# A change to a kernel

A Trainium2 kernel in raw Bass. Each change is traced through the code before it is run; then its result is given, and at the end why.

## The inputs

The reference program's inputs, by name, type and shape:

~~~text
x: float32 [3125, 128]
src: int32 [103125]
dst: int32 [103125]
edge_attr_64: float32 [103125, 64]
L0_gnn_W1: float32 [128, 128]
L0_gnn_b1: float32 [128]
L0_gnn_W2: float32 [128, 128]
L0_gnn_b2: float32 [128]
L1_gnn_W: float32 [128, 128]
L1_gnn_att: float32 [4, 32]
L2_gnn_gamma: float32 [128]
L2_gnn_beta: float32 [128]
L2_gnn_Wl: float32 [128, 256]
L2_gnn_bl: float32 [256]
L2_gnn_Wr: float32 [128, 256]
L2_gnn_br: float32 [256]
L2_gnn_att: float32 [2, 128]
L2_gnn_res_W: float32 [128, 128]
L2_gnn_bias: float32 [128]
L3_gnn_k2f_W: float32 [64, 128]
L3_gnn_Wi: float32 [128, 128]
L3_gnn_bi: float32 [128]
L3_gnn_Wj: float32 [128, 128]
L3_gnn_bj: float32 [128]
L3_gnn_res_int_W1: float32 [3, 128, 128]
L3_gnn_res_int_b1: float32 [3, 128]
L3_gnn_res_int_W2: float32 [3, 128, 128]
L3_gnn_res_int_b2: float32 [3, 128]
L3_gnn_dense_W: float32 [128, 128]
L3_gnn_dense_b: float32 [128]
L3_gnn_u: float32 [128]
L3_gnn_res_at_W1: float32 [2, 128, 128]
L3_gnn_res_at_b1: float32 [2, 128]
L3_gnn_res_at_W2: float32 [2, 128, 128]
L3_gnn_res_at_b2: float32 [2, 128]
~~~

## The kernel

This version passes the check below. Parts that the changes do not touch are left out, as marked.

~~~python
import math
from contextlib import ExitStack
import numpy as np
import concourse.bass as bass
from concourse import mybir
ALU = mybir.AluOpType
ACT = mybir.ActivationFunctionType
AX = mybir.AxisListType
F32 = mybir.dt.float32
I32 = mybir.dt.int32
BF16 = mybir.dt.bfloat16
FP16 = mybir.dt.float16
P = 128
F = 128
WIN = 20
PARTS = 3
WROWS = WIN * PARTS
HROWS = 64
SUB = 4
TILE = P * SUB
# ... lines 21 to 28 stand in the diff
CAP = 17.0
NEAR = 2.0 ** 97
CHUNK = 512
BANKS = 8
GROUP = 24
# ... lines 34 to 44 left out
        self.t, self.slot, self.rounds = t, slot, rounds
        self.two = slot % 2
def over_tiles(eng, tiles, stages, head=1, ring=RING):
    full = tiles // ring
# ... lines 49 to 62 left out
def wait_count(eng, sem, count):
    if not isinstance(count, int) or count > 0:
        eng.wait_ge(sem, count)
class Kernel:
    def __init__(self, nc, ctx, ins, out):
        self.nc, self.ctx, self.ins, self.out = nc, ctx, ins, out
        self.n_nodes = ins["x"].shape[1] * P
        self.blocks = ins["x"].shape[1]
        self.tiles = ins["src_flat"].shape[0]
        self.last_stage = ExitStack()
    def sb(self, name, shape, dt=F32):
        return self.ctx.enter_context(self.nc.sbuf_tensor(name, shape, dt))
# ... lines 75 to 87 left out
        self.ctx, self.sems, self.pool_dma = ExitStack(), [], []
    def sem(self, name):
        s = self.ctx.enter_context(self.nc.semaphore(f"{self.name}_{name}"))
        self.sems.append(s)
        return s
# ... lines 93 to 98 left out
    def block(self):
        return self.nc.Block(f"{self.name}_{self.nc.next_id()}", no_gpsimd_drain=not self.pool_dma)
# ... lines 101 to 119 left out
def load_everything(k):
    nc, ins = k.nc, k.ins
    B, T, N = k.blocks, k.tiles, k.n_nodes
    k.bank = [k.ctx.enter_context(nc.psum_tensor(f"bank{i}", [P, CHUNK], F32)) for i in range(BANKS)]
# ... lines 124 to 126 left out
    k.fa, k.fb = k.fab[:, 0, :], k.fab[:, 1, :]
    k.acc = k.sb("acc", [P, 2, N])
    k.partial = k.sb("partial", [P, HEADS2 * T * WIN])
    k.inv_sqrt_deg_nm = k.sb("inv_sqrt_deg_nm", [P, B])
# ... lines 131 to 133 left out
    k.wide = k.sb("wide", [P, 2, N])
# ... lines 135 to 139 left out
    k.dst_f = k.sb("dst_f", [P, T * SUB])
    k.local, k.member = (k.partial[:, N + i * T * SUB:N + (i + 1) * T * SUB] for i in (4, 5))
    k.first = k.sb("first", [P, T])
    k.base = k.sb("base", [P, T])
    k.base_i = k.sb("base_i", [P, T], I32)
    k.first_i = k.base_i
    k.win_off = k.sb("win_off", [P, 1])
    k.win_step = k.sb("win_step", [P, 1])
    k.passes_i = k.sb("passes_i", [P, 1], I32)
    k.rebuild_i = k.sb("rebuild_i", [P, 1], I32)
    k.spare = k.sb("spare", [P, 1])
# ... lines 151 to 156 left out
    k.rows = k.wide[:, :, :].rearrange("p a n -> p (a n)")[:, 0:T * WIN]
    k.best = k.sb("best", [1, 2 * HEADS1])
    k.running = k.sb("running", [1, HEADS1])
    k.inverse = k.sb("inverse", [P, B * HEADS1])
    k.soft1 = Heads(k, 1, HEADS1, STRIDE1, T)
    k.soft2 = Heads(k, 2, HEADS2, STRIDE2, T)
    k.neg_raw = k.sb("neg_raw", [P, 2])
    k.neg_top = k.sb("neg_top", [P, T])
# ... lines 165 to 171 stand in the diff
    k.always = k.sb("always", [P, 1])
    k.ident = k.sb("ident", [P, P])
    k.ones = k.sb("ones", [P, P])
# ... lines 175 to 180 left out
    spare = k.wide[:, :, :].rearrange("p a n -> p (a n)")[:, 2 * N - (DEEP - RING) * SUB * 2 * F:]
# ... lines 182 to 184 left out
    k.msg = [k.sb(f"msg{i}", [P, SUB, F]) for i in range(2)]
# ... lines 186 to 193 left out
    room = k.h[:, :, :].rearrange("p b f -> p (b f)")
# ... lines 195 to 197 left out
    more = room[:, 2 * SUB * 2 * F + TILE:].bitcast(BF16)
    k.more_windows = [more[:, i * 2 * F:(i + 1) * 2 * F] for i in range(2)]
    k.more_places = more[:, 4 * F:4 * F + TILE]
    k.counts = [a[:, :, :].rearrange("p a n -> p (a n)").bitcast(FP16)[:, 0:GROUP * k.cells].rearrange(
        "p (t c) -> p t c", c=k.cells) for a in (k.wide, k.fab)]
    k.cell_hot = [k.g[i][:, :, :].rearrange("p j f -> p (j f)").bitcast(FP16)[:, 0:SUB * k.cells].rearrange(
        "p (j c) -> p j c", c=k.cells) for i in range(RING)]
    k.low_hot = [k.zact[i % 2][:, i // 2, :].bitcast(FP16)[:, 0:TILE].rearrange("p (j n) -> p j n", n=P)
                 for i in range(RING)]
    k.src_row = [k.zact[i][:, 1, :].bitcast(I32) for i in range(2)]
    k.edge_rows = [k.sb(f"edge_rows{i}", [P, TILE]) for i in range(2)]
    k.attr = [rows[:, 0:2 * P] for rows in k.edge_rows]
    k.factor = k.edge_rows[0][0:k.soft1.cells, 0:T]
    k.table1 = nc.dram_tensor("table1", [N, F], F32).ap()
# ... lines 212 to 218 stand in the diff
    k.w = {}
    loads = []
    k.sources = k.sb("sources", [P, T * SUB], I32)
    early = k.sources[:, :].bitcast(F32)
    for i, name in enumerate(("L0_gnn_W1", "L0_gnn_W2", "L0_gnn_b1", "L0_gnn_b2")):
# ... lines 224 to 241 left out
    columns = k.sb("columns", [P, 32])
# ... lines 243 to 250 left out
    for name in ("L3_gnn_res_int_b1", "L3_gnn_res_int_b2", "L3_gnn_res_at_b1", "L3_gnn_res_at_b2"):
        for l in range(ins[name].shape[0]):
            column(f"{name}{l}", ins[name][l].rearrange("(f o) -> f o", o=1))
    for name in ("L2_gnn_bl", "L2_gnn_br", "L3_gnn_bj"):
        n = ins[name].shape[0]
        weight(name, ins[name].rearrange("(o f) -> o f", o=1).to_broadcast([P, n]), [P, n])
# ... lines 257 to 267 stand in the diff
    with Stage(k, "setup") as st:
        loaded, made, flat = st.sem("loaded"), st.sem("made"), st.sem("flat")
        cast = st.sem("cast")
        with st.block() as block:
            @block.sync
            def _(sp):
                with nc.allow_non_contiguous_dma(reason="first destinations"):
                    for dst, src in edges:
                        sp.dma_start(dst[:, :], src).then_inc(loaded, 16)
                sp.wait_ge(loaded, 16 * len(edges))
            @block.gpsimd
            def _(pool):
                pool.iota(k.iota_i[:, :], pattern=[[1, k.cells]], base=0, channel_multiplier=0).then_inc(made, 1)
                pool.iota(k.iota_pi[:, :], pattern=[[0, 1]], base=0, channel_multiplier=1).then_inc(made, 1)
                one, two = k.soft1, k.soft2
# ... lines 283 to 325 left out
                for a in (one, two):
                    pool.affine_select(out=a.far[:, :], in_=a.far[:, :], compare_op=ALU.not_equal, fill=-FAR,
                                       base=-WROWS, pattern=[[0, a.cells]], channel_multiplier=1)
                    pool.affine_select(out=a.place[:, :], in_=a.place[:, :], compare_op=ALU.not_equal, fill=1.0,
                                       base=-a.stride, pattern=[[-1, WIN]], channel_multiplier=1)
# ... lines 331 to 334 left out
                pool.affine_select(out=two.own[:, :], in_=two.own[:, :], compare_op=ALU.is_ge, fill=0.0,
                                   base=STRIDE2 - 1, pattern=[[STRIDE2, HEADS2]],
                                   channel_multiplier=-1).then_inc(flat, 1)
                pool.wait_ge(flat, 3)
                pool.affine_select(out=one.place[:, :], in_=one.place[:, :], compare_op=ALU.not_equal, fill=1.0,
                                   base=-2 * STRIDE1, pattern=[[-1, WIN]], channel_multiplier=1).then_inc(flat, 1)
                pool.wait_ge(flat, 4)
                pool.affine_select(out=one.place[:, :], in_=one.place[:, :], compare_op=ALU.not_equal, fill=1.0,
                                   base=-3 * STRIDE1, pattern=[[-1, WIN]], channel_multiplier=1).then_inc(made, 1)
            @block.vector
            def _(dve):
# ... lines 346 to 348 left out
                    dve.memset(pair[HROWS:P, :], 0.0)
                for window in k.window:
                    dve.memset(window[:, :], 0.0)
# ... lines 352 to 358 stand in the diff
                dve.tensor_scalar(k.always[:, :], k.iota_p[:, :], WROWS - 0.5, None, ALU.is_gt)
                dve.tensor_scalar(k.iota_w[:, :], k.iota_p[:, :], -1.0, 1.0 / PARTS, ALU.add,
                                  ALU.mult).then_inc(cast, 1)
                dve.wait_ge(cast, 2)
                dve.tensor_scalar(k.iota_w[:, :], k.iota_w[:, :], ROUND, None, ALU.add).then_inc(cast, 1)
                dve.wait_ge(cast, 3)
                dve.tensor_scalar(k.iota_w[:, :], k.iota_w[:, :], -ROUND, None, ALU.add)
# ... lines 366 to 371 stand in the diff
    nc, T = k.nc, k.tiles
    with Stage(k, "windows") as st:
        placed, local = st.sem("placed"), st.sem("local")
        with st.block() as block:
            @block.vector
            def _(dve):
                dve.tensor_scalar(k.base[:, :], k.first[:, :], k.win_off[:, 0:1], None, ALU.add).then_inc(placed, 1)
                dve.wait_ge(placed, 1)
                dve.tensor_tensor(k.local[:, :].rearrange("p (t j) -> p t j", j=SUB),
                                  k.dst_f[:, :].rearrange("p (t j) -> p t j", j=SUB),
                                  k.base[:, :].unsqueeze(2).to_broadcast([P, T, SUB]),
                                  ALU.subtract).then_inc(local, 1)
                dve.tensor_scalar(k.base_i[:, :], k.base[:, :], 0.0, float(k.n_nodes - WIN), ALU.max, ALU.min)
                dve.tensor_scalar(k.win_off[:, :], k.win_off[:, :], k.win_step[:, 0:1], None, ALU.add)
                dve.wait_ge(local, 1)
                dve.tensor_scalar(k.member[:, :], k.local[:, :], 0.0, None, ALU.is_ge).then_inc(placed, 1)
# ... lines 388 to 390 left out
def local_blocks(k):
    cols = k.tiles * SUB
# ... lines 393 to 397 left out
        self.placed, self.local, self.limited = st.sem("placed"), st.sem("local"), st.sem("limited")
        self.turned, self.copied, self.stored = st.sem("local_turned"), st.sem("local_copied"), st.sem("local_stored")
# ... lines 400 to 410 left out
    for b, at, n in local_blocks(k):
        pe.transpose(k.bank[b][0:n, 0:P], k.local[:, at:at + n], k.ident[:, :]).then_inc(lo.turned, 1)
def copy_locals(k, act, lo):
    for b, at, n in local_blocks(k):
# ... lines 415 to 417 left out
    flat = k.local_rows.rearrange("t (j e) -> (t j) e", e=P)
    for b, at, n in local_blocks(k):
# ... lines 420 to 424 left out
    passes = ceil_div(k.n_nodes, WIN)
    place_windows(k)
    with Stage(k, "choice") as st:
        counted, summed, step = st.sem("counted"), st.sem("summed"), st.sem("step")
# ... lines 429 to 443 left out
            def _(pe):
                pe.wait_ge(counted, 1)
                pe.matmul(k.bank[0][:, 0:1], k.ones[:, :], k.small[:, 0:1], start=True,
                          stop=True).then_inc(summed, 1)
    k.passes = nc.values_load(k.passes_i[0:1, 0:1], min_val=1, max_val=passes,
                              skip_runtime_bounds_check_because="it is 1 or the number of windows")
# ... lines 450 to 455 left out
            def _(dve):
                dve.memset(k.win_off[:, :], 0.0)
# ... lines 458 to 461 left out
        ready, taken = st.sem("product_ready"), st.sem("product_taken")
        with st.block() as block:
            @block.tensor
            def _(pe):
                for c in range(count):
                    wait_count(pe, taken, c + 1 - BANKS)
                    product(pe, c, k.bank[c % BANKS]).then_inc(ready, 1)
# ... lines 469 to 474 left out
                def _(act):
                    taker(act)
            else:
                @block.vector
                def _(dve):
                    taker(dve)
def add_to_nodes(k, name, src, dst):
    def product(pe, c, bank):
        lo, hi = chunks(k.n_nodes)[c]
# ... lines 484 to 487 left out
        lo, hi = chunks(k.n_nodes)[c]
# ... lines 489 to 493 left out
        self.weight, self.bias, self.table, self.parts = weight, bias, table, parts
        self.width = weight.shape[1]
def project(k, name, src, jobs, clears=(), residual=None, late=(), fetch=()):
    J, cs = len(jobs), chunks(k.n_nodes)
    width = jobs[0].width
    per = CHUNK // width
    units = [(lo, min(lo + per, k.blocks)) for lo in range(0, k.blocks, per)]
    U, S = len(units), RING
    split = J - 1
    held = k.wide[:, :, :].rearrange("p a n -> p (a n)")
# ... lines 504 to 508 left out
    def rows(u, i):
        n = columns(u)
        kept = held[:, u * CHUNK:u * CHUNK + n] if jobs[i].table is not None else flat(u % S)[:, 0:n]
        return kept.rearrange("p (b f) -> p b f", f=width)
# ... lines 513 to 520 left out
    with Stage(k, name) as st:
        ready, taken, cut1, cut2 = st.sem("ready"), st.sem("taken"), st.sem("cut1"), st.sem("cut2")
        rounded = [st.sem(f"rounded{c}") for c in range(PARTS)]
        stored, kept = [st.sem(f"stored{i}") for i in range(S)], st.sem("kept")
        residual_ready, residual_taken, cleared = st.sem("residual_ready"), st.sem("residual_taken"), st.sem("cleared")
        fetched = st.sem("fetched")
        with st.block() as block:
# ... lines 528 to 597 left out
            def _(sp):
                def store_rows(u):
                    lo, hi = units[u]
                    for i, job in enumerate(jobs):
                        if job.table is not None:
                            sp.wait_ge(taken, u * J + i + 1)
                            sp.dma_start(job.table[lo * P:hi * P, :].rearrange("(b p) f -> p b f", p=P),
                                         rows(u, i)).then_inc(kept, 16)
                def store_pieces(u):
                    lo, hi = units[u]
                    sp.wait_ge(rounded[2], u + 1)
                    sp.dma_start(jobs[split].parts[lo * P:hi * P, :, :].rearrange("(b p) c f -> p b c f", p=P),
                                 piece(u)).then_inc(stored[u % S], 16)
# ... lines 611 to 615 left out
                    if n >= 3:
                        store_pieces(n - 3)
                wait_count(sp, kept, 16 * U * sum(job.table is not None for job in jobs))
# ... lines 619 to 625 stand in the diff
    def cut(a, g):
        return a[:, groups[g][0] * width:groups[g][1] * width]
    with Stage(k, name) as st:
        rounded, left = ([st.sem(f"rounded{c}") for c in range(PARTS)],
                         [st.sem(f"left{c}") for c in range(PARTS - 1)])
        with st.block() as block:
            @block.scalar
            def _(act):
                for g in range(G):
                    act.copy(cut(parts[0], g), cut(rows, g)).then_inc(rounded[0], 1)
                for c in range(1, PARTS):
                    for g in range(G):
                        act.wait_ge(left[c - 1], g + 1)
                        act.copy(cut(parts[c], g), cut(rest, g)).then_inc(rounded[c], 1)
            @block.vector
            def _(dve):
                for c in range(PARTS - 1):
                    for g in range(G):
                        dve.wait_ge(rounded[c], g + 1)
                        if c > 0:
# ... lines 646 to 651 stand in the diff
    by_scalar = (1, 3, 5) if relu and turned is None else (1, 4)
    mean, inverse = k.stat, k.stat2
    room = k.wide[:, 1, :]
    half_stats = room[:, 0:6 * B].rearrange("p (b s) -> p b s", s=6)
    apart, both, spread_in, var, root, offset = (room[:, (6 + i) * B:(7 + i) * B] for i in range(6))
# ... lines 657 to 660 left out
    with Stage(k, name) as st:
        counted, step, varied, rooted = st.sem("counted"), st.sem("step"), st.sem("varied"), st.sem("rooted")
        inverted, offset_ready = st.sem("inverted"), st.sem("offset_ready")
        cut, pool_normed, dve_normed, act_normed = (st.sem("cut"), st.sem("pool_normed"), st.sem("dve_normed"),
                                                    st.sem("act_normed"))
        turned_ready, taken, totalled = st.sem("turned_ready"), st.sem("taken"), st.sem("totalled")
# ... lines 667 to 759 left out
def gather(k, pool, table, g, gathers_begun, rows_loaded, t):
    pool.sem_inc(gathers_begun, 1)
    for j in range(SUB):
        mine = k.sources[:, t.t * SUB + j:t.t * SUB + j + 1]
# ... lines 764 to 766 left out
def gather_sems(st, ring=RING):
# ... lines 768 to 771 left out
def repeated(k, one_pass, rows=False):
    reset_windows(k)
    with k.nc.Fori(0, k.passes):
        if not rows:
            place_windows(k)
# ... lines 777 to 831 stand in the diff
                dve.tensor_copy(k.soft1.att[0][:, :].rearrange("p (h n) -> p h n", h=HEADS1),
                                k.att1[:, :].unsqueeze(2).to_broadcast([F, HEADS1, STRIDE1]))
                dve.wait_ge(att_turned, 1)
# ... lines 835 to 880 stand in the diff
        self.t = g * GROUP
def over_groups(eng, tiles, lags, body):
    full, rest = tiles // GROUP, tiles % GROUP
    n = full + (rest > 0)
# ... lines 885 to 897 left out
def count_cells(k):
    with Stage(k, "cells") as st:
        step = st.sem("step")
        with st.block() as block:
            @block.vector
            def _(dve):
                dve.scalar_tensor_tensor(out=k.cell, in0=k.local[:, :], scalar=1.0, in1=k.src_high,
                                         op0=ALU.add, op1=ALU.add).then_inc(step, 1)
                dve.wait_ge(step, 1)
                dve.tensor_tensor(k.cell, k.cell, k.member[:, :], ALU.mult).then_inc(step, 1)
                dve.wait_ge(step, 2)
# ... lines 909 to 917 stand in the diff
                dve.wait_ge(step, 1)
                dve.tensor_scalar(k.src_high, src_f, 1.0 / P, -(P - 1) / (2.0 * P), ALU.mult,
                                  ALU.add).then_inc(step, 1)
                dve.wait_ge(step, 2)
                dve.tensor_scalar(k.src_high, k.src_high, ROUND, None, ALU.add).then_inc(step, 1)
                dve.wait_ge(step, 3)
                dve.tensor_scalar(k.src_high, k.src_high, -ROUND, None, ALU.add).then_inc(step, 1)
# ... lines 925 to 929 left out
def cell_one_hots(k, dve, slot, t, first_low=0):
    for j in range(SUB):
        q = bass.ds(t * SUB + j, 1)
        hot = dve.tensor_scalar(k.cell_hot[slot][:, j, :], k.iota_c[:, :], k.cell[:, q], None, ALU.is_equal)
        if j >= first_low:
            hot = dve.tensor_scalar(k.low_hot[slot][:, j, :], k.iota_c[:, 0:P], k.src_low[:, q], None, ALU.is_equal)
# ... lines 936 to 938 left out
        mm = pe.matmul(bank[:, 0:k.cells], k.low_hot[slot][:, j, :], k.cell_hot[slot][:, j, :],
                       start=(j == 0), stop=(j == SUB - 1))
# ... lines 941 to 948 left out
        mm = pe.matmul(out, parts[c][:, b * P:(b + 1) * P],
                       k.counts[g.par][:, 0:g.size, b * WIN:(b + 1) * WIN],
                       start=(b == 0 and c == 0), stop=(b == k.blocks - 1 and c == PARTS - 1))
# ... lines 952 to 961 left out
    for lo in range(0, g.size, BATCH):
        n = min(BATCH, g.size - lo)
        for i, at in enumerate(window_bases(k, pool, g.t + lo, n)):
# ... lines 965 to 973 left out
            summed, kept, adds_begun, added = st.sem("summed"), st.sem("kept"), st.sem("adds_begun"), st.sem("added")
# ... lines 975 to 979 left out
                def _(dve):
                    def hots(now):
                        if now is None:
                            return
                        for i in range(now.size):
                            wait_count(dve, counted, now.t + i + 1 - RING)
                            cell_one_hots(k, dve, i % RING, now.t + i, 1).then_inc(hot_ready, 1)
                    over_groups(dve, k.tiles, (0,), hots)
                @block.gpsimd
                def _(pool):
                    def adds(now):
                        if now is not None:
                            add_windows(k, pool, kept, adds_begun, added, now)
                    over_groups(pool, k.tiles, (0,), adds)
                    pool.wait_ge(added, k.tiles)
# ... lines 995 to 1062 left out
        hot_ready, counted, evicted, stored, free = (st.sem("hot_ready"), st.sem("counted"), st.sem("evicted"),
                                                     st.sem("stored"), st.sem("free"))
        with st.block() as block:
            @block.vector
            def _(dve):
                with dve.Fori(0, k.rebuild) as t:
                    dve.wait_ge(free, t + 1)
                    cell_one_hots(k, dve, 0, t).then_inc(hot_ready, 1)
            @block.tensor
            def _(pe):
                with pe.Fori(0, k.rebuild) as t:
                    pe.wait_ge(hot_ready, t + 1)
                    cell_counts(k, pe, 0, k.bank[0]).then_inc(counted, 1)
            @block.scalar
            def _(act):
                with act.Fori(0, k.rebuild) as t:
                    act.wait_ge(counted, t + 1)
                    act.copy(k.counts[0][:, 0, :], k.bank[0][:, 0:k.cells]).then_inc(evicted, 1)
            @block.sync
            def _(sp):
                sp.sem_inc(free, 1)
                with sp.Fori(0, k.rebuild) as t:
                    sp.wait_ge(evicted, t + 1)
                    sp.dma_start(k.all_counts[bass.ds(t, 1), :, :].rearrange("t p c -> (t p) c"),
                                 k.counts[0][:, 0, :]).then_inc(stored, 16)
                    sp.wait_ge(stored, t * 16 + 16)
                    sp.sem_inc(free, 1)
# ... lines 1090 to 1095 left out
            summed, kept, adds_begun, added = st.sem("summed"), st.sem("kept"), st.sem("adds_begun"), st.sem("added")
# ... lines 1097 to 1119 left out
                def _(act):
                    def keep(now):
                        if now is not None:
                            keep_block_sums(k, act, summed, added, kept, now)
                    over_groups(act, k.tiles, (0,), keep)
                @block.gpsimd
                def _(pool):
                    def adds(now):
                        if now is not None:
                            add_windows(k, pool, kept, adds_begun, added, now)
                    over_groups(pool, k.tiles, (0,), adds)
                    pool.wait_ge(added, k.tiles)
# ... lines 1132 to 1139 left out
    for i, at in enumerate(ends):
        slot = 2 * pair.slot + i
# ... lines 1142 to 1154 left out
    last = SENT
    full = k.out.shape[0] // CHUNK
# ... lines 1157 to 1170 left out
            copied, msg_ready, same_ready = st.sem("copied"), st.sem("msg_ready"), st.sem("same_ready")
# ... lines 1172 to 1174 left out
            high_ready, rest_ready, mid_ready, low_ready = (st.sem("high_ready"), st.sem("rest_ready"),
                                                            st.sem("mid_ready"), st.sem("low_ready"))
# ... lines 1177 to 1352 left out
    repeated(k, one_pass, rows=True)
# ... lines 1354 to 1357 left out
    ring, held = (DEEP + 2, DEEP + 2) if gat else (2 * DEEP, DEEP)
# ... lines 1359 to 1361 left out
    def rows(t):
        if gat:
            return (k.g + k.more_g)[t.slot]
        both = k.g[t.slot // 2][:, :, :].rearrange("p j f -> p (j f)")
        return both[:, t.slot % 2 * TILE:(t.slot % 2 + 1) * TILE].rearrange("p (j f) -> p j f", f=F)
# ... lines 1367 to 1376 left out
        first = t.two * cells if gat else 0
# ... lines 1378 to 1404 left out
        raised_ready, turned, weight_ready = st.sem("raised_ready"), st.sem("turned"), st.sem("weight_ready")
        sums_ready, kept = st.sem("sums_ready"), st.sem("kept")
        copied, sums_turned = st.sem("copied"), st.sem("sums_turned")
        cells_ready, top_turned, top_kept, best = (st.sem("cells_ready"), st.sem("top_turned"),
                                                   st.sem("top_kept"), st.sem("best"))
        lo = Locals(st)
# ... lines 1411 to 1422 left out
            def _(pool):
                for n in range(k.tiles):
                    t = Tile(n, n % ring, n // ring)
                    wait_count(pool, sums_ready, n + 1 - ring)
                    gather(k, pool, table, rows(t), gathers_begun, rows_loaded, t)
# ... lines 1428 to 1588 left out
    flat = k.partial[:, 0:k.tiles * WIN]
    with Stage(k, "addm") as st:
        step, turned, spread, raised = st.sem("step"), st.sem("turned"), st.sem("spread"), st.sem("raised")
# ... lines 1592 to 1594 left out
        added, rows_added, rescaled = st.sem("added"), st.sem("rows_added"), st.sem("rescaled")
# ... lines 1596 to 1706 left out
    flat = k.rows[0:heads, :]
# ... lines 1708 to 1711 left out
        added, rows_added, adds_begun = st.sem("added"), st.sem("rows_added"), st.sem("adds_begun")
# ... lines 1713 to 1805 left out
    B, heads, c = k.blocks, HEADS1, F // HEADS1
    cs = chunks(k.n_nodes)
    with Stage(k, "div1") as st:
        sums_turned, step, ready, taken = st.sem("sums_turned"), st.sem("step"), st.sem("ready"), st.sem("taken")
# ... lines 1810 to 1812 left out
            def _(pool):
                for lo, hi in cs:
                    even = k.acc[:, 0, lo:hi]
                    pool.tensor_tensor(even, even, k.acc[:, 1, lo:hi], ALU.add).then_inc(joined, 1)
# ... lines 1817 to 1849 left out
def divide_gat(k):
    B, heads = k.blocks, HEADS2
    cs = chunks(k.n_nodes)
    srcs = [k.acc[:, 0, :], k.acc[:, 1, :], k.fb]
    with Stage(k, "div2") as st:
        sums_turned, step, ready = st.sem("sums_turned"), st.sem("step"), st.sem("ready")
        taken, summed = st.sem("taken"), st.sem("summed")
        with st.block() as block:
# ... lines 1858 to 1871 left out
            def _(dve):
# ... lines 1873 to 1880 left out
                for i, (lo, hi) in enumerate(cs):
                    x = k.x[:, lo // P:hi // P, :]
                    dve.wait_ge(ready, i + 1)
                    dve.tensor_tensor(x, x, k.bank[4 + i % 2][:, 0:hi - lo].rearrange("p (b f) -> p b f", f=F),
                                      ALU.add).then_inc(summed, 1)
                    for h in range(heads):
                        dve.wait_ge(summed, (heads + 1) * i + h + 1)
# ... lines 1888 to 1892 left out
                        mm.then_inc(summed, 1)
                    dve.wait_ge(summed, (heads + 1) * (i + 1))
                    dve.sem_inc(taken, 1)
def gcn_layer(k):
    nc, B, N = k.nc, k.blocks, k.n_nodes
    split_sources(k)
    count_degrees(k)
    own_rows = k.wide[:, 0, :]
# ... lines 1901 to 1907 stand in the diff
    second_convolution(k)
def first_convolution(k, parts):
    units = [(lo // P, hi // P) for lo, hi in chunks(k.n_nodes)]
    U = len(units)
    rows, room, sums = k.wide[:, 0, :], k.wide[:, 1, :], k.acc[:, 0, :]
    def columns(a, u):
# ... lines 1914 to 1918 left out
    with Stage(k, "conv1") as st:
        product_ready, shifted, scaled, turned = (st.sem("product_ready"), st.sem("shifted"), st.sem("scaled"),
                                                  st.sem("turned"))
# ... lines 1922 to 2004 left out
            def _(pe):
                for u, (lo, hi) in enumerate(units):
                    for b in range(lo, hi):
                        mm = pe.matmul(k.bank[u][:, (b - lo) * P:(b - lo + 1) * P], sums[:, b * P:(b + 1) * P],
                                       k.w["L0_gnn_W2"][:, :], start=True, stop=True)
                    mm.then_inc(product_ready, 1)
# ... lines 2011 to 2039 left out
            def _(act):
                for u, (lo, hi) in enumerate(units):
                    act.wait_ge(topped, u + 1)
                    for b in range(lo, hi):
                        m = act.activation(logits[:, b, :], logits[:, b, :], ACT.Exp, bias=top[:, b:b + 1],
                                           accum_out=total[:, b:b + 1])
                    m.then_inc(raised, 1)
# ... lines 2047 to 2066 left out
    def one_pass():
        attend(k, "add", k.soft1, k.table1, k.parts1)
        merge_additive(k)
# ... lines 2070 to 2081 left out
    def one_pass():
        attend(k, "gat", k.soft2, k.table2, k.parts2)
        merge_gat(k)
# ... lines 2085 to 2095 left out
            def _(act):
                act.preload_act_table_set("natural_log_exp_and_others")
                for c, (lo, hi) in enumerate(cs):
                    act.wait_ge(folded, c + 1)
                    act.activation(low[:, lo:hi], low[:, lo:hi], ACT.Exp).then_inc(raised, 1)
                    act.wait_ge(raised, c + 1)
                    act.activation(low[:, lo:hi], low[:, lo:hi], ACT.Ln, bias=k.half[:, 0:1],
                                   scale=0.5).then_inc(logged, 1)
            @block.tensor
            def _(pe):
                for c, (lo, hi) in enumerate(cs):
                    pe.wait_ge(soft_ready, c + 1)
                    pe.matmul(k.bank[c][:, 0:hi - lo], weight, soft[:, lo:hi], start=True,
                              stop=True).then_inc(ready, 1)
# ... lines 2110 to 2172 left out
            def _(pe):
                for n, layer, lo, hi in steps:
                    pe.wait_ge(joined, n + 1)
                    pe.matmul(k.bank[n % BANKS][:, 0:hi - lo], layer.weight, soft[:, lo:hi], start=True,
                              stop=True).then_inc(ready, 1)
            @block.gpsimd
            def _(pool):
                for n, layer, lo, hi in steps:
                    if by_pool[n]:
                        wait_count(pool, rows_ready, rows_so_far(n) - C)
                        wait_count(pool, ready, n + 1 - C)
                        pool.tensor_scalar(soft[:, lo:hi], layer.src[:, lo:hi], CAP, None,
                                           ALU.min).then_inc(pool_capped, 1)
                pool.wait_ge(pool_capped, sum(by_pool))
# ... lines 2187 to 2242 left out
            def _(pe):
                turn_locals(k, pe, places)
            @block.scalar
            def _(act):
                copy_locals(k, act, places)
            @block.vector
            def _(dve):
                place(k, dve, places)
                dve.tensor_scalar(k.spare[:, :], k.iota_p[:, :], float(k.n_nodes), None, ALU.add)
                for lo in range(0, N, k.cells):
                    hi = min(lo + k.cells, N)
                    dve.tensor_scalar(k.iota_n[:, lo:hi], k.iota_c[:, 0:hi - lo], float(lo - N // 2), None, ALU.add)
                dve.tensor_copy(k.src_f, k.sources[:, :])
                dve.tensor_scalar(k.src_c, k.sources[:, :], float(-(N // 2)), None, ALU.add)
            @block.sync
            def _(sp):
                store_locals(k, sp, places)
# ... lines 2260 to 2268 left out
            def _(sp):
                for n, table in enumerate(tables):
                    wait_count(sp, added, n - 2)
                    sp.dma_start(bufs[n % 3].rearrange("p (b f) -> p b f", f=F),
                                 table[0:k.n_nodes, :].rearrange("(b p) f -> p b f", p=P)).then_inc(loaded[n % 3], 16)
# ... lines 2274 to 2320 left out
            def _(sp):
                sp.dma_start(k.out[0:full * P, :].rearrange("(b p) f -> p b f", p=P),
                             k.x[:, 0:full, :]).then_inc(stored, 16)
                sp.dma_start(k.out[full * P:n, :], k.x[0:n - full * P, full, :]).then_inc(stored, 16)
                sp.wait_ge(stored, 32)
# ... lines 2326 to 2368 left out
~~~

## The check

Each version is built for the chip and then run in the instruction-level simulator with its race detector on. The run must end, and the outputs must be finite and agree with the reference within bounds. A version can fail by a data race, a semaphore race, a deadlock, NaN or inf, wrong values, a read of memory that it has not written, or a refusal by the build. The simulator fills memory that was never written with NaN and refuses most reads of bytes that still belong to an earlier tile.

## Change 1, to the kernel above

~~~diff
--- before.py
+++ after.py
@@ -21,8 +21,6 @@
 SENT = SUB - 1
 RING = 4
 DEEP = 6
-DIGIT = 64
-COUNT = 2 * SUB
 ROUND = 1.5 * 2 ** 23
 FAR = 2.0 ** 100
 LN2 = math.log(2.0)
@@ -165,7 +163,6 @@
     k.weight_sum = k.sb("weight_sum", [P, T])
     k.iota_i = k.wide[:, 0, 0:k.cells].bitcast(I32)
     k.iota_c = k.sb("iota_c", [P, k.cells], FP16)
-    k.iota_d = k.sb("iota_d", [P, DIGIT], BF16)
     k.iota_pi = k.sb("iota_pi", [P, 1], I32)
     k.iota_p = k.sb("iota_p", [P, 1])
     k.iota_w = k.sb("iota_w", [P, 1])
@@ -212,7 +209,6 @@
     k.table2 = nc.dram_tensor("table2", [N, 2 * F], F32).ap()
     k.parts1 = nc.dram_tensor("parts1", [N, PARTS, F], BF16).ap()
     k.parts2 = nc.dram_tensor("parts2", [N, PARTS, 2 * F], BF16).ap()
-    k.isd = nc.dram_tensor("isd", [N], F32).ap()
     k.local_rows = nc.dram_tensor("local_rows", [T, TILE], BF16).ap()
     k.sums = [nc.dram_tensor(f"sums{j}", [N + P, F], F32).ap() for j in range(SENT)]
     k.all_counts = nc.dram_tensor("counts", [T, P, k.cells], FP16).ap()
@@ -257,11 +253,12 @@
     k.att1 = k.sb("att1", [F, HEADS1])
     one, two = k.soft1, k.soft2
     k.att1_col = k.sb("att1_col", [F, 1])
-    loads.append((k.att1_col, ins["L1_gnn_att"].rearrange("h (c o) -> (h c) o", o=1)))
     k.att2_rows = k.fb[0:HEADS2, 0:F]
-    loads.append((k.att2_rows, ins["L2_gnn_att"]))
-    loads.append((k.x, ins["x"]))
     k.late_loads = loads
+    k.att_loads = [(k.att1_col, ins["L1_gnn_att"].rearrange("h (c o) -> (h c) o", o=1)),
+                   (k.att2_rows, ins["L2_gnn_att"])]
+    k.x_loaded, k.att_loaded, k.rest_loaded, k.zeroed = (
+        k.ctx.enter_context(nc.semaphore(name)) for name in ("x_loaded", "att_loaded", "rest_loaded", "sums_zeroed"))
     edges = [(k.dst_i, ins["dst_edges"]), (k.first_i, ins["dst_first"].to_broadcast([P, T])),
              (k.src_i, ins["src_edges"])]
     per_head = F // HEADS1
@@ -352,7 +349,6 @@
                 dve.wait_ge(made, 3)
                 for table in (two.place, two.own):
                     dve.tensor_copy(table[two.cells:2 * two.cells, :], table[0:two.cells, :])
-                dve.tensor_copy(k.iota_d[:, :], k.iota_i[:, 0:DIGIT])
                 dve.tensor_copy(k.iota_c[:, :], k.iota_i)
                 dve.tensor_copy(k.iota_p[:, :], k.iota_pi[:, :]).then_inc(cast, 1)
                 dve.wait_ge(cast, 1)
@@ -366,6 +362,7 @@
                 dve.wait_ge(loaded, 16 * len(edges))
                 dve.tensor_copy(k.first[:, :], k.first_i[:, :])
                 dve.tensor_copy(k.dst_f[:, :], k.dst_i[:, :]).then_inc(cast, 1)
+                dve.memset(k.inv_sqrt_deg_nm[:, :], 0.0)
                 dve.memset(k.win_off[:, :], 0.0)
                 dve.memset(k.win_step[:, :], 0.0)
 def place_windows(k):
@@ -619,7 +616,7 @@
                 wait_count(sp, fetched, 16 * len(fetch))
                 for i in range(S):
                     sp.wait_ge(stored[i], 16 * ceil_div(U - i, S))
-def split_rows(k, name, rows, rest, parts):
+def split_rows(k, name, rows, rest, parts, late=()):
     width = rows.shape[1] // k.blocks
     groups = [(b, min(b + 5, k.blocks)) for b in range(0, k.blocks, 5)]
     G = len(groups)
@@ -646,6 +643,11 @@
                             dve.wait_ge(left[c - 1], g + 1)
                         dve.tensor_tensor(cut(rest, g), cut(rows if c == 0 else rest, g), cut(parts[c], g),
                                           ALU.subtract).then_inc(left[c], 1)
+            @block.sync
+            def _(sp):
+                for landed, count in late:
+                    sp.wait_ge(landed, count)
+        st.sems.extend(landed for landed, count in late)
 def normalise(k, name, src, dst, relu=False, weigh=None, turned=None, func=None, scale=1.0, bias=0.0, total=None):
     B, cs = k.blocks, chunks(k.n_nodes)
     G = len(cs)
@@ -777,55 +779,136 @@
         one_pass()
         k.nc.all_engine_barrier()
 def count_degrees(k):
-    nc, cols, highs = k.nc, k.tiles * SUB, k.n_nodes // DIGIT
-    steps = cols // COUNT
-    high_f, work = k.wide[:, 0, 0:cols], k.wide[:, 1, 0:cols]
-    high, low = k.acc[:, 0, :].bitcast(BF16)[:, 0:cols], k.acc[:, 1, :].bitcast(BF16)[:, 0:cols]
-    found = k.h[0:highs, 0, 0:DIGIT]
-    iota_rows = k.msg[0][:, :, :].rearrange("p j f -> p (j f)").bitcast(BF16)[:, 0:DIGIT * COUNT].rearrange(
-        "p (n c) -> p n c", c=COUNT)
-    def rows(t, n, offset):
-        return k.g[t.slot][:, :, :].rearrange("p j f -> p (j f)").bitcast(BF16)[
-            :, offset:offset + COUNT * n].rearrange("p (n c) -> p n c", c=COUNT)
-    def high_rows(t):
-        return rows(t, highs, 0)
-    def low_rows(t):
-        return rows(t, DIGIT, COUNT * highs)
-    def one_hots(eng, out, digits, n, t):
-        return eng.tensor_tensor(out, digits[:, bass.ds(t.t * COUNT, COUNT)].unsqueeze(1).to_broadcast([P, n, COUNT]),
-                                 iota_rows[:, 0:n, :], ALU.is_equal)
-    with Stage(k, "deg") as st:
-        step, digits, high_ready, low_ready, counted = (st.sem("step"), st.sem("digits"), st.sem("high_ready"),
-                                                        st.sem("low_ready"), st.sem("counted"))
-        rooted, inverted, stored, spread = st.sem("rooted"), st.sem("inverted"), st.sem("stored"), st.sem("spread")
-        cleared, zeroed = st.sem("cleared"), st.sem("zeroed")
-        loaded, att_turned, att_masked = st.sem("loaded"), st.sem("att_turned"), st.sem("att_masked")
-        late = 16 * len(k.late_loads)
+    nc, T, B, W = k.nc, k.tiles, k.blocks, WIN
+    halves = [(at, min(P, T - at)) for at in range(0, T, P)]
+    items = len(halves) * W
+    held = k.acc[:, :, :].rearrange("p a n -> p (a n)").bitcast(FP16)
+    more = k.h[:, :, :].rearrange("p b f -> p (b f)").bitcast(FP16)
+    room = held.shape[1] // (T * SUB)
+    same = [(held if w < room else more)[:, w % room * T * SUB:(w % room + 1) * T * SUB] for w in range(W)]
+    spare = [k.g[i][:, :, :].rearrange("p j f -> p (j f)") for i in range(DEEP)]
+    local = spare[0].bitcast(FP16)[:, 0:T * SUB]
+    one = spare[0].bitcast(FP16)[:, T * SUB:T * SUB + 1]
+    base_of = spare[1][:, 0:len(halves)]
+    found = spare[1][:, P:P + items]
+    node, high, low = (spare[1][:, (2 + i) * P:(2 + i) * P + items] for i in range(3))
+    per_low = spare[2].bitcast(FP16).shape[1] // P
+    high_hot = spare[5].bitcast(FP16)[:, 0:items * B].rearrange("p (c n) -> p c n", n=B)
+    groups = [range(lo, min(lo + 5, W)) for lo in range(0, W, 5)]
+    based, tallied, summed = k.bank[0][:, 0:len(halves)], k.bank[1], k.bank[2][:, 0:B]
+    deg = k.inv_sqrt_deg_nm
+    def low_hot(c, n):
+        flat = spare[2 + c // per_low].bitcast(FP16)
+        return flat[0:n, c % per_low * P:(c % per_low + 1) * P]
+    def one_pass():
+        with Stage(k, "deg") as st:
+            placed, local_ready, same_ready = st.sem("placed"), st.sem("local_ready"), st.sem("same_ready")
+            turned, taken, numbered, step = st.sem("turned"), st.sem("taken"), st.sem("numbered"), st.sem("step")
+            group_tallied, copied = st.sem("group_tallied"), st.sem("copied")
+            low_ready, high_ready, added = st.sem("low_ready"), st.sem("high_ready"), st.sem("added")
+            with st.block() as block:
+                @block.vector
+                def _(dve):
+                    dve.tensor_scalar(k.base[:, :], k.first[:, :], k.win_off[:, 0:1], None,
+                                      ALU.add).then_inc(placed, 1)
+                    dve.memset(one, 1.0).then_inc(placed, 1)
+                    dve.wait_ge(placed, 1)
+                    dve.tensor_tensor(local.rearrange("p (t j) -> p t j", j=SUB),
+                                      k.dst_f[:, :].rearrange("p (t j) -> p t j", j=SUB),
+                                      k.base[:, :].unsqueeze(2).to_broadcast([P, T, SUB]),
+                                      ALU.subtract).then_inc(local_ready, 1)
+                    dve.tensor_scalar(k.win_off[:, :], k.win_off[:, :], k.win_step[:, 0:1], None, ALU.add)
+                    dve.wait_ge(local_ready, 1)
+                    for w in range(W):
+                        dve.tensor_scalar(same[w], local, float(w), None, ALU.is_equal).then_inc(same_ready, 1)
+                    dve.wait_ge(taken, 1)
+                    for i, (at, n) in enumerate(halves):
+                        dve.tensor_scalar(node[0:n, i * W:(i + 1) * W], k.iota_c[0:n, 0:W], base_of[0:n, i:i + 1], None,
+                                          ALU.add).then_inc(numbered, 1)
+                    dve.wait_ge(numbered, len(halves))
+                    for i, (at, n) in enumerate(halves):
+                        mine = slice(i * W, (i + 1) * W)
+                        dve.tensor_scalar(high[0:n, mine], node[0:n, mine], 1.0 / P, -(P - 1) / (2.0 * P), ALU.mult,
+                                          ALU.add).then_inc(step, 1)
+                    dve.wait_ge(step, len(halves))
+                    for i, (at, n) in enumerate(halves):
+                        mine = slice(i * W, (i + 1) * W)
+                        dve.tensor_scalar(high[0:n, mine], high[0:n, mine], ROUND, None, ALU.add).then_inc(step, 1)
+                    dve.wait_ge(step, 2 * len(halves))
+                    for i, (at, n) in enumerate(halves):
+                        mine = slice(i * W, (i + 1) * W)
+                        dve.tensor_scalar(high[0:n, mine], high[0:n, mine], -ROUND, None, ALU.add).then_inc(step, 1)
+                    dve.wait_ge(step, 3 * len(halves))
+                    for i, (at, n) in enumerate(halves):
+                        mine = slice(i * W, (i + 1) * W)
+                        dve.scalar_tensor_tensor(out=low[0:n, mine], in0=high[0:n, mine], scalar=-float(P),
+                                                 in1=node[0:n, mine], op0=ALU.mult, op1=ALU.add).then_inc(step, 1)
+                    dve.wait_ge(step, 4 * len(halves))
+                    for i, (at, n) in enumerate(halves):
+                        for c in range(i * W, (i + 1) * W):
+                            hot = dve.tensor_scalar(low_hot(c, n), k.iota_c[0:n, 0:P], low[0:n, c:c + 1], None,
+                                                    ALU.is_equal)
+                    hot.then_inc(low_ready, 1)
+                    for g, group in enumerate(groups):
+                        dve.wait_ge(copied, len(halves) * (g + 1))
+                        for i, (at, n) in enumerate(halves):
+                            for w in group:
+                                c = i * W + w
+                                hot = dve.tensor_scalar(high_hot[0:n, c, :], k.iota_c[0:n, 0:B], high[0:n, c:c + 1],
+                                                        found[0:n, c:c + 1], ALU.is_equal, ALU.mult)
+                        hot.then_inc(high_ready, 1)
+                    dve.wait_ge(added, 1)
+                    dve.tensor_tensor(deg[:, :], deg[:, :], summed, ALU.add)
+                @block.tensor
+                def _(pe):
+                    pe.wait_ge(placed, 1)
+                    for i, (at, n) in enumerate(halves):
+                        mm = pe.matmul(based[0:n, i:i + 1], k.base[0:1, at:at + n], k.ones[0:1, 0:1], start=True,
+                                       stop=True)
+                    mm.then_inc(turned, 1)
+                    pe.wait_ge(placed, 2)
+                    for group in groups:
+                        for w in group:
+                            pe.wait_ge(same_ready, w + 1)
+                            edges = same[w].rearrange("p (t j) -> p t j", j=SUB)
+                            for i, (at, n) in enumerate(halves):
+                                for j in range(SUB):
+                                    mm = pe.matmul(tallied[0:n, i * W + w:i * W + w + 1], edges[:, at:at + n, j], one,
+                                                   start=j == 0, stop=j == SUB - 1)
+                        mm.then_inc(group_tallied, 1)
+                    pe.wait_ge(low_ready, 1)
+                    done = 0
+                    for g, group in enumerate(groups):
+                        pe.wait_ge(high_ready, g + 1)
+                        for i, (at, n) in enumerate(halves):
+                            for w in group:
+                                c = i * W + w
+                                done += 1
+                                mm = pe.matmul(summed, low_hot(c, n), high_hot[0:n, c, :], start=done == 1,
+                                               stop=done == items)
+                    mm.then_inc(added, 1)
+                @block.scalar
+                def _(act):
+                    act.wait_ge(turned, 1)
+                    for i, (at, n) in enumerate(halves):
+                        last = act.copy(base_of[0:n, i:i + 1], based[0:n, i:i + 1])
+                    last.then_inc(taken, 1)
+                    for g, group in enumerate(groups):
+                        act.wait_ge(group_tallied, g + 1)
+                        for i, (at, n) in enumerate(halves):
+                            mine = slice(i * W + group.start, i * W + group.stop)
+                            act.copy(found[0:n, mine], tallied[0:n, mine]).then_inc(copied, 1)
+    with nc.Fori(0, k.passes):
+        one_pass()
+        nc.all_engine_barrier()
+    with Stage(k, "roots") as st:
+        rooted, att_turned, att_masked = st.sem("rooted"), st.sem("att_turned"), st.sem("att_masked")
         with st.block() as block:
-            @block.gpsimd
-            def _(pool):
-                pool.memset(k.fa[:, :], 0.0).then_inc(cleared, 1)
             @block.vector
             def _(dve):
-                dve.tensor_scalar(work, k.dst_f[:, :], 1.0 / DIGIT, -(DIGIT - 1) / (2.0 * DIGIT), ALU.mult,
-                                  ALU.add).then_inc(step, 1)
-                dve.wait_ge(step, 1)
-                dve.tensor_scalar(work, work, ROUND, None, ALU.add).then_inc(step, 1)
-                dve.wait_ge(step, 2)
-                dve.tensor_scalar(high_f, work, -ROUND, None, ALU.add).then_inc(step, 1)
-                dve.wait_ge(step, 3)
-                dve.tensor_copy(iota_rows, k.iota_d[:, :].unsqueeze(2).to_broadcast([P, DIGIT, COUNT])).then_inc(
-                    digits, 1)
-                dve.tensor_copy(high, high_f).then_inc(digits, 1)
-                dve.scalar_tensor_tensor(out=low, in0=high_f, scalar=-float(DIGIT), in1=k.dst_f[:, :],
-                                         op0=ALU.mult, op1=ALU.add).then_inc(digits, 1)
-                dve.wait_ge(digits, 3)
-                def both(t):
-                    wait_count(dve, counted, t.t + 1 - RING)
-                    one_hots(dve, high_rows(t), high, highs, t).then_inc(high_ready, 1)
-                    one_hots(dve, low_rows(t), low, DIGIT, t).then_inc(low_ready, 1)
-                over_tiles(dve, steps, [(0, both)])
-                dve.wait_ge(loaded, late)
+                dve.wait_ge(rooted, 1)
+                dve.reciprocal(deg[:, :], deg[:, :])
+                dve.wait_ge(k.att_loaded, 16 * len(k.att_loads))
                 dve.tensor_scalar(k.att1[:, :], k.head_mask[:, :], k.att1_col[:, 0:1], None,
                                   ALU.mult).then_inc(att_masked, 1)
                 dve.wait_ge(att_masked, 1)
@@ -835,46 +918,18 @@
                 for h in range(HEADS2):
                     dve.tensor_copy(k.soft2.att[h][:, h * STRIDE2:h * STRIDE2 + WIN],
                                     k.bank[1][:, h:h + 1].to_broadcast([F, WIN]))
-                dve.wait_ge(rooted, 1)
-                dve.reciprocal(found, found).then_inc(inverted, 1)
             @block.tensor
             def _(pe):
-                def counts(t):
-                    pe.wait_ge(high_ready, t.t + 1)
-                    pe.wait_ge(low_ready, t.t + 1)
-                    for c in range(COUNT):
-                        first = isinstance(t.t, int) and t.t == 0 and c == 0
-                        mm = pe.matmul(k.bank[0][0:highs, 0:DIGIT], high_rows(t)[:, :, c], low_rows(t)[:, :, c],
-                                       start=first, stop=c == COUNT - 1, skip_group_check=True)
-                    mm.then_inc(counted, 1)
-                over_tiles(pe, steps, [(0, counts)])
-                pe.wait_ge(loaded, late)
+                pe.wait_ge(k.att_loaded, 16 * len(k.att_loads))
                 pe.transpose(k.bank[1][:, 0:HEADS2], k.att2_rows[:, :],
                              k.ident[0:HEADS2, 0:HEADS2]).then_inc(att_turned, 1)
             @block.scalar
             def _(act):
-                act.wait_ge(counted, steps)
-                act.activation(found, k.bank[0][0:highs, 0:DIGIT], ACT.Sqrt, bias=k.ones[0:highs, 0:1],
-                               scale=1.0).then_inc(rooted, 1)
+                act.activation(deg[:, :], deg[:, :], ACT.Sqrt, bias=k.ones[:, 0:1], scale=1.0).then_inc(rooted, 1)
             @block.sync
             def _(sp):
-                with nc.allow_non_contiguous_dma(reason="bias and attention columns"):
-                    for dst, src in k.late_loads:
-                        full = dst[:, :, :] if len(dst.shape) == 3 else dst[:, :]
-                        sp.dma_start(full, src).then_inc(loaded, 16)
-                sp.wait_ge(cleared, 1)
-                for table in k.sums:
-                    sp.dma_start(table[0:k.n_nodes, :].rearrange("(b p) f -> p b f", p=P),
-                                 k.fa[:, :].rearrange("p (b f) -> p b f", f=F)).then_inc(zeroed, 16)
-                    sp.dma_start(table[k.n_nodes:k.n_nodes + P, :], k.fa[:, 0:F]).then_inc(zeroed, 16)
-                sp.wait_ge(inverted, 1)
-                sp.dma_start(k.isd.rearrange("(h l) -> h l", l=DIGIT), found).then_inc(stored, 16)
-                sp.wait_ge(stored, 16)
-                with nc.allow_non_contiguous_dma(reason="one number per node"):
-                    sp.dma_start(k.inv_sqrt_deg_nm[:, :], k.isd.rearrange("(b p) -> p b", p=P)).then_inc(spread, 16)
-                sp.wait_ge(loaded, late)
-                sp.wait_ge(spread, 16)
-                sp.wait_ge(zeroed, 32 * SENT)
+                sp.wait_ge(k.x_loaded, 16)
+        st.sems.extend([k.x_loaded, k.att_loaded])
 class Group:
     def __init__(self, g, pair, par, size):
         self.g, self.pair, self.par, self.size = g, pair, par, size
@@ -909,9 +964,26 @@
                 dve.tensor_scalar(k.cell, k.cell, -1.0, None, ALU.add)
 def split_sources(k):
     with Stage(k, "digits") as st:
-        step = st.sem("step")
+        step, cleared = st.sem("step"), st.sem("cleared")
         src_f = k.cell
+        zeros = k.edge_rows[0][:, 0:F]
         with st.block() as block:
+            @block.gpsimd
+            def _(pool):
+                pool.memset(zeros, 0.0).then_inc(cleared, 1)
+            @block.sync
+            def _(sp):
+                sp.dma_start(k.x[:, :, :], k.ins["x"]).then_inc(k.x_loaded, 16)
+                with k.nc.allow_non_contiguous_dma(reason="bias and attention columns"):
+                    for dst, src in k.att_loads:
+                        sp.dma_start(dst[:, :], src).then_inc(k.att_loaded, 16)
+                    for dst, src in k.late_loads:
+                        sp.dma_start(dst[:, :], src).then_inc(k.rest_loaded, 16)
+                sp.wait_ge(cleared, 1)
+                for table in k.sums:
+                    sp.dma_start(table[0:k.n_nodes, :].rearrange("(b p) f -> p b f", p=P),
+                                 zeros.unsqueeze(1).to_broadcast([P, k.blocks, F])).then_inc(k.zeroed, 16)
+                    sp.dma_start(table[k.n_nodes:k.n_nodes + P, :], zeros).then_inc(k.zeroed, 16)
             @block.vector
             def _(dve):
                 dve.tensor_copy(src_f, k.src_i).then_inc(step, 1)
@@ -1901,7 +1973,8 @@
     own = own_rows.rearrange("p (b f) -> p b f", f=F)
     normalise(k, "n0", k.x, own, relu=True, weigh=k.inv_sqrt_deg_nm, turned=k.acc[:, 0, :])
     parts = node_parts(k)
-    split_rows(k, "parts0", own_rows, k.wide[:, 1, :], parts)
+    split_rows(k, "parts0", own_rows, k.wide[:, 1, :], parts,
+               late=[(k.rest_loaded, 16 * len(k.late_loads)), (k.zeroed, 32 * SENT)])
     build_counts(k, parts)
     first_convolution(k, parts)
     sum_counted(k, parts)
~~~

### Trace

1. The diff, hunk by hunk:
   - Constants and allocations: `DIGIT`, `COUNT`, `k.iota_d` and `k.isd` go.
   - Loads: `k.x` and the two attention loads leave `late_loads`. Four semaphores are taken in `k.ctx`: `x_loaded`, `att_loaded`, `rest_loaded`, `zeroed`.
   - Setup: the `iota_d` copy goes, and a memset of `k.inv_sqrt_deg_nm` arrives.
   - `split_rows`: gains `late`, a sync body and `st.sems.extend`.
   - `count_degrees`: rewritten as stage "deg" inside `Fori(0, k.passes)`, using `acc`, `h`, `g[0..5]` and banks 0, 1 and 2; then stage "roots" with bank 1.
   - `split_sources`: starts every late DMA and zeroes the sums tables from `edge_rows[0][:, 0:F]`.
   - `gcn_layer`: passes `late` to "parts0".

2. Removed names. `iota_d`, `DIGIT`, `COUNT` and `isd` are used in printed code only by removed lines. `inv_sqrt_deg_nm` is still written, now by memset, the deg add, Sqrt and reciprocal. This closes on the printed lines.

3. Early loads. `k.x` is issued in "digits" and awaited by `sp.wait_ge(k.x_loaded, 16)` in "roots", before n0 reads it. `att_loads` has 2 entries, so both the DVE and the PE wait for 32, the full count. The rest are awaited at 16*len in "parts0", and `zeroed` at 32 * 3 = 96 for 6 DMAs. The Trainium skill (DMA page) says only the full count shows that data has landed, and every wait here is for the full total. Does any of these destinations hold `k.src_i`, which the DVE reads in the same stage? The lines placing `src_i` are left out, so nothing is concluded.

4. Does anything need the late weights before "parts0"? The deg and roots stages read `first`, `dst_f`, `iota_c`, `ones`, `ident`, `att1_col`, `att2_rows` and `head_mask`. The attention operands have their own wait. The first printed use of an L0 weight is `k.w["L0_gnn_W2"]` in `second_convolution`, after "parts0". The body of normalise is mostly left out. `zeros` is not rewritten by printed code before 96 is reached.

5. Semaphore clears. `st.sems.extend([k.x_loaded, k.att_loaded])` comes after the block whose engines awaited the final values, so no increment is outstanding when they are cleared. The same holds for `rest_loaded` and `zeroed`. How Stage clears its list is left out. With `late=()` the sync body emits nothing.

6. Scratch extents. `g[i]` is 1024 fp32, or 2048 fp16, judging by `SUB * 2 * F`. `per_low` = 16, so `spare[2..4]` hold 48 one-hots. With two halves there are 40 items, the last at c=39, slot 2+2=4, position 7. `high_hot` needs 40*B fp16, 1000 for B=25. `node`, `high` and `low` start at 256, 384 and 512 in `spare[1]` and are 40 wide, disjoint from `found` at 128..167. `same[w]` takes `room` windows in `acc` and the rest in `h`. Whether 20 fit depends on T and B, which are not printed.

7. Arithmetic. `based` takes row 0 of `k.base` by a K=1 matmul, giving base[t] on partition t. `node` = base + w. `high` = round(node/128 - 127/256), the floor, as in the `src_high` lines. `low` = node - 128*high. The product `summed[low, high]` is node-major [p, b], as `deg` expects. Counts are at most 512 per tile, exact in fp16. A node at or past N gets high >= B and matches no column. Large local values may round in fp16 but do not become 0..19. Sqrt(deg + 1) and then reciprocal give the old result.

8. Passes. `win_off` starts at 0 from setup, and `place_windows` adds `win_step` = 0. Each deg pass adds the step, and `repeated` resets before later use. `k.base_i`, `k.local` and `k.member` are untouched. Whether the omitted "choice" lines leave `win_off` at zero is not visible.

9. DVE hazards in deg. `base` is awaited through placed 1 before the subtraction. `local_ready` precedes `same`. `numbered` and the four `step` waits (2, 4, 6, 8) cover node → high → high → high → low → one-hot. Is placed 1 certain to mean base, when the memset also increments it? Both are DVE instructions on a strict FIFO, so the first increment belongs to base. The wait for 2 covers `one`.

10. PSUM accumulation flags in bank 1. Every column's four matmuls are adjacent, with `start=j == 0`. The next column's start clears bits over the bank but keeps data, and the finished columns are never accumulated again. Numerically sound. In bank 2, start is given only at done=1 and stop at 40, and DVE reads after `added`.

11. Who touches bank 1, and when? PE, trip g=0: waits same_ready 1..5, writes columns 0..4 and 20..24 of `tallied`, then `mm.then_inc(group_tallied, 1)`. ACT, trip g=0: `act.wait_ge(group_tallied, 1)`, then `act.copy(found[0:n, mine], tallied[0:n, mine])`, reading columns 0..4 and then 20..24. PE, trip g=1: its only wait is `pe.wait_ge(same_ready, w + 1)` for w=5, satisfied by the DVE; it then writes column 5 of the same `k.bank[1]`. Is there a PE wait on `copied`? The only `copied` wait is in the DVE body. PE next waits for `low_ready`, after all four tally groups.

12. Could another edge order them? `same_ready` is raised by the DVE loop, which runs all 20 windows before `taken` and never waits for ACT's copies. So ACT's group-0 read and PE's group-1 write are unordered. Middle trip g=2 has the same shape: ACT reads columns 5..9 while PE writes from 10. At the last trip, g=3, PE has finished bank 1, so only that read is clean. Columns are disjoint, but the Trainium skill's PSUM page says TensorE writing and ScalarE reading one bank and quadrant together collide even at disjoint columns, and asks for a guard by bank. Partitions 0..n-1 share quadrants on both sides.

13. Other banks. `based` in bank 0 is read after `turned`, and PE does not write bank 0 again in the pass. In "roots", PE writes bank 1 after the all-engine barrier, and DVE reads it after a wait on `att_turned`. Some printed passing code gives successive producer/consumer units different banks (`k.bank[u]`, `k.bank[c % BANKS]`, `k.bank[4 + i % 2]`); bank 1 in deg departs from that.

14. Weighing. The arithmetic, counts and late waits hold on the printed lines. The one fault established is bank 1: PE writes groups 1, 2 and 3 while ACT reads groups 0, 1 and 2, with nothing ordering them. It lies in the first deg pass, ahead of any output. Remaining doubt is whether the two overlap enough, or whether the detector works by bytes rather than by bank, plus unseen aliasing of `src_i`. The forecast is a PSUM bank conflict.

Verdict before the run: it fails with a data race (chance of passing: 36 in 100).

### Result

The version failed with a data race.

~~~text
PsumBankConflict: PSUM bank conflict (core 0): Activation READ(bank1) and the earlier PE WRITE(bank1) both use PSUM bank 1, partitions 0-31, and nothing orders them: the earlier instruction is PE instruction #65 and engine Activation is only synchronized with PE instructions through #43.
Prior Instruction I-557 :  PE Matmult out=[dt.float32@bank1_set+27:[[512, 74], [1, 1]]] in=[dt.float16@gathered0_set+808:[[2048, 128], [1, 1]], dt.float16@acc_set+6169:[[12800, 128], [4, 74]]] start_tensor_calc=False stop_tensor_calc=False tile_size=(128, 128) tile_position=(0, 0) 
Current Instruction I-719 : ACT TensorCopy wait:S[deg_group_tallied]>=1 out=[dt.float32@gathered1_set+128:[[1024, 128], [1, 5]]] in=[dt.float32@bank1_set:[[512, 128], [1, 5]]]  update:S[deg_copied]++1
Prior Instruction Traceback:
  File 
~~~

## Trying a fix

Steps 11 and 12 found it. ACT's wait on `deg_group_tallied` 1 covers group 0, through PE #43; PE #65 is group 1's write of column 27 (second half, w=7). Each group needs its own bank, which removes the conflict and adds no wait on the copies.

~~~diff
--- before.py
+++ after.py
@@ -796,5 +796,6 @@
     high_hot = spare[5].bitcast(FP16)[:, 0:items * B].rearrange("p (c n) -> p c n", n=B)
     groups = [range(lo, min(lo + 5, W)) for lo in range(0, W, 5)]
-    based, tallied, summed = k.bank[0][:, 0:len(halves)], k.bank[1], k.bank[2][:, 0:B]
+    based, summed = k.bank[0][:, 0:len(halves)], k.bank[2][:, 0:B]
+    tallied = [k.bank[3 + g] for g in range(len(groups))]
     deg = k.inv_sqrt_deg_nm
     def low_hot(c, n):
@@ -868,5 +869,5 @@
                     mm.then_inc(turned, 1)
                     pe.wait_ge(placed, 2)
-                    for group in groups:
+                    for g, group in enumerate(groups):
                         for w in group:
                             pe.wait_ge(same_ready, w + 1)
@@ -874,5 +875,5 @@
                             for i, (at, n) in enumerate(halves):
                                 for j in range(SUB):
-                                    mm = pe.matmul(tallied[0:n, i * W + w:i * W + w + 1], edges[:, at:at + n, j], one,
+                                    mm = pe.matmul(tallied[g][0:n, i * W + w:i * W + w + 1], edges[:, at:at + n, j], one,
                                                    start=j == 0, stop=j == SUB - 1)
                         mm.then_inc(group_tallied, 1)
@@ -898,5 +899,5 @@
                         for i, (at, n) in enumerate(halves):
                             mine = slice(i * W + group.start, i * W + group.stop)
-                            act.copy(found[0:n, mine], tallied[0:n, mine]).then_inc(copied, 1)
+                            act.copy(found[0:n, mine], tallied[g][0:n, mine]).then_inc(copied, 1)
     with nc.Fori(0, k.passes):
         one_pass()
~~~

`WIN` 20 gives four groups, so the tallies take banks 3 to 6 of 8, apart from `based` in 0 and `summed` in 2. ACT reads a group's bank only after `group_tallied`, and PE returns to it only after the barrier that ends the pass. Columns and counts stay the same. The remaining risk is a fault that the early stop hid, likely in the late loads, whose destinations are partly left out. Chance of passing: 80 in 100.

The patched version passed the check.

The pass confirms the cause and that nothing else in the change fails this check; the patched version was not run on a chip. The patch cures the fault, adds no wait and keeps the overlap of tallies and copies, at the price of three more banks. "Each group needs its own bank" is too strong: a PE wait on `copied` before each later group would also order the accesses. The code shows no other place to mend.

## Why change 1 failed

The rule is on the Trainium skill's PSUM page: two engines in one bank and quadrant at the same time collide even at disjoint columns, so the guard goes by bank and quadrant, or simply by bank.

Before the change the degree matmuls accumulated in bank 0, and ACT's Sqrt read it only after `act.wait_ge(counted, steps)`, when the last had finished. Draining in groups let PE write on during a read.

A chip would be exposed too: by that page an overlap raises `PSUM_COLLISION` and mostly corrupts the read (not run).

The trace in hindsight. The forecast was right. Steps 11 and 12 decided it and hold. The recounts of 40 items, 96 for `zeroed` and step waits 2, 4, 6, 8 agree with the code. The result settles step 14's doubt about bytes or banks: for two engines in one PSUM bank and quadrant, the checker works by bank and quadrant, not by bytes. The message also gives the sizes step 6 lacked: T = 202 and N = 3200, so 12800 // 808 = 15 windows fit in `acc` and 5 fall in `h`. Steps 3, 5 and 8 left `src_i` aliasing, `Stage` clearing and the "choice" lines open. The patched version keeps that code and passes, so it shows no failure there in the simulator.

To carry over. When a change lets TensorE fill a PSUM bank in groups while another engine drains finished groups, look for a PE wait on that drain before PE next writes the same bank and quadrant, or for groups that share no bank and quadrant; disjoint columns of one bank are not enough.
